# A change to a kernel

A Trainium2 kernel in Tile. Each change is traced through the code before it is run; then its result is given, and at the end why.

## The reference

~~~python
import numpy as np
import jax
import jax.numpy as jnp
def _softmax(x, axis=-1):
    return jax.nn.softmax(x, axis=axis)
def _gelu(x):
    return jax.nn.gelu(x, approximate=True)
def _silu(x):
    return jax.nn.silu(x)
def _sigmoid(x):
    return jax.nn.sigmoid(x)
def _layernorm(x, axis=-1, eps=1e-05):
    m = jnp.mean(x, axis=axis, keepdims=True)
    v = jnp.var(x, axis=axis, keepdims=True)
    return (x - m) / jnp.sqrt(v + eps)
def _scatter_add(tgt, idx, src, axis=0):
    return tgt.at[idx].add(src)
def _segment_sum(src, seg, n):
    return jax.ops.segment_sum(src, seg, n)
kernel_name = 'mk_gnn_preln_d1_gnn_r8_1a4c0d'
def setup_inputs(seed: int=0):
    np.random.seed(seed)
    _w = jnp.asarray
    def _rec_inputs():
        import jax
        import jax.numpy as jnp
        _gk = jax.random.key(seed)
        x = -0.0005121 + 1.001 * jax.random.normal(jax.random.fold_in(_gk, 1), (6250, 64), jnp.float32)
        _s = jax.random.randint(jax.random.fold_in(_gk, 2), (100000,), 0, 6250, jnp.int32)
        _d = jax.random.randint(jax.random.fold_in(_gk, 3), (100000,), 0, 6250, jnp.int32)
        _loop = jnp.arange(6250, dtype=jnp.int32)
        src = jnp.concatenate([_s, _d, _loop])
        dst = jnp.concatenate([_d, _s, _loop])
        _o = jnp.argsort(dst, stable=True)
        src = src[_o]
        dst = dst[_o]
        edge_attr_64 = -8.16379e-05 + 0.999858 * jax.random.normal(jax.random.fold_in(_gk, 12), (206250, 64), jnp.float32)
        return (x, src, dst, edge_attr_64)
    x, src, dst, edge_attr_64 = _rec_inputs()
    def _L0_gnn_setup():
        import jax, jax.numpy as jnp
        import numpy as np
        N_NODES = 6250
        N_EDGES = 200000
        HID = 64
        key = jax.random.key(seed)
        ks = jax.random.split(key, 8)
        node_feat = jax.random.normal(ks[0], (N_NODES, HID), dtype=jnp.float32)
        edge_feat = jax.random.normal(ks[1], (N_EDGES, HID), dtype=jnp.float32)
        src = jax.random.randint(ks[2], (N_EDGES,), 0, N_NODES, dtype=jnp.int32)
        dst = jax.random.randint(ks[3], (N_EDGES,), 0, N_NODES, dtype=jnp.int32)
        s1 = 1.0 / np.sqrt(HID)
        s2 = 1.0 / np.sqrt(2 * HID)
        W1 = jax.random.uniform(ks[4], (HID, 2 * HID), jnp.float32, -s1, s1)
        b1 = jax.random.uniform(ks[5], (2 * HID,), jnp.float32, -s1, s1)
        W2 = jax.random.uniform(ks[6], (2 * HID, HID), jnp.float32, -s2, s2)
        b2 = jax.random.uniform(ks[7], (HID,), jnp.float32, -s2, s2)
        return {'node_feat': node_feat, 'edge_feat': edge_feat, 'src': src, 'dst': dst, 'W1': W1, 'b1': b1, 'W2': W2, 'b2': b2}
    _L0_gnn_all = _L0_gnn_setup()
    _L0_gnn_in = {k: v for k, v in _L0_gnn_all.items() if k in ('W1', 'b1', 'W2', 'b2')}
    del _L0_gnn_all
    return {'x': x, 'src': src, 'dst': dst, 'edge_attr_64': edge_attr_64, 'L0_gnn_W1': _L0_gnn_in['W1'], 'L0_gnn_b1': _L0_gnn_in['b1'], 'L0_gnn_W2': _L0_gnn_in['W2'], 'L0_gnn_b2': _L0_gnn_in['b2']}
def reference(x, src, dst, edge_attr_64, L0_gnn_W1, L0_gnn_b1, L0_gnn_W2, L0_gnn_b2):
    import jax
    import jax.numpy as jnp
    def _L0_gnn_ref(node_feat, edge_feat, src, dst, W1, b1, W2, b2):
        import jax, jax.numpy as jnp
        import numpy as np
        N_NODES = 6250
        N_EDGES = 200000
        HID = 64
        msg = node_feat[src] + edge_feat
        agg = jax.ops.segment_sum(msg, dst, num_segments=node_feat.shape[0])
        h = jax.nn.relu(agg @ W1 + b1)
        return h @ W2 + b2
    h = jnp.maximum(_layernorm(x, axis=-1), 0.0)
    x = x + _L0_gnn_ref(h, edge_attr_64, src, dst, L0_gnn_W1, L0_gnn_b1, L0_gnn_W2, L0_gnn_b2)
    return x
_drawn_inputs = setup_inputs
def setup_inputs(seed=0):
    import zlib
    import numpy as np
    out = dict(_drawn_inputs(seed))
    spreads = {}
    factors = {'L0_gnn_b1': 7.07, 'L0_gnn_b2': 3.761}
    for name, (base, spread) in spreads.items():
        noise = np.random.default_rng([zlib.crc32(name.encode()), seed]).standard_normal(out[name].shape)
        drawn = base * np.exp(spread * noise) if base else spread * noise
        out[name] = jnp.asarray(drawn.astype(out[name].dtype))
    for name, factor in factors.items():
        out[name] = (out[name] * factor).astype(out[name].dtype)
    return out
~~~

## The kernel

This version passes the check below. Parts that the changes do not touch are left out, as marked.

~~~python
import struct
from contextlib import ExitStack
import concourse.bass as bass
import concourse.tile as tile
from concourse import mybir
from concourse.bass import ds
from concourse.masks import make_identity
from concourse._compat import with_exitstack
F32 = mybir.dt.float32
BF16 = mybir.dt.bfloat16
I32 = mybir.dt.int32
I16 = mybir.dt.int16
U8 = mybir.dt.uint8
F8 = mybir.dt.float8e5
F32R = mybir.dt.float32r
AF = mybir.ActivationFunctionType
OP = mybir.AluOpType
AX = mybir.AxisListType
PSUM = bass.MemoryType.PSUM
P = 128
N = 6250
E = 206250
D = 64
HID = 128
EPS = 1e-5
NP = 126
J = 8
G = -(-E // (P * J))
GN = 256
GB = 2
W = 42
CN = 42
JQ = 4
JP = 3
CT = JQ * JP
CE = CT * P
CQ = JP * P
QS = (0, 9, 20, 24)
WQ = 18
QP = 32
assert WQ <= QP and JQ * QP == 128 and QS[-1] + WQ == CN
WR = 64
WR_BITS = 6
ACOLS = N + W + WR
GP = 20
GA = G - GP
EA = GA * P * J
JL = 4
assert (E - (G - 1) * P * J) <= P * JL and J % JL == 0
HI = 49
LO_BITS = 7
DST_BITS = 13
V = 3
SLOTS = 127
NX = 14
BT = 84
BN = V * BT
NW = 23
SB = 3
ST = 6
STEPS = BT // ST
FRESH = 8
# ... lines 63 to 77 stand in the diff
LAST_HOT_AT = (2, 5)
TAKE = 0
PLACE = 3
GROUPS = (1, 3)
LAST_GROUPS = (1, 5)
LAYERS = {11: 2}
LAST_LAYERS = {1: 2, 4: 2, 7: 2}
BY_VECTOR = 24
BTL = 56
PAIR = 2 * ST
WPC = 64
TILES = (NW - 1) * BT + BTL
NWIN = TILES - NX
NS = NWIN * V
IC = -(-NWIN // P)
PC = -(-IC // 2)
FAR = 16383
NC = NS // CN
CV = CN // V
assert NC * CN == NS and BN % CN == 0 and CV * V == CN and NX == CV
RC = P // JQ
NT = -(-NC // RC)
L1 = 256
NR = GN * P * J // L1 // P
Q1 = 64
QA = Q1 + P
assert Q1 % 32 == 0 and Q1 + 96 <= GA < QA
DUMP = N + 2
A8 = 8
WS = 4
WL = 2
WE = 4
MARK = 0x4300
DIGIT_BITS = 0x4200
ONE = 0x3c
TOP = 0x60
HOTS = 3
ROWS = 2
EB = 36
# ... lines 117 to 129 stand in the diff
@with_exitstack
def gnn_kernel(ctx: ExitStack, tc: tile.TileContext, x, src_t, dst_t, dst_g, edge, w1, b1, w2, b2, out):
    nc = tc.nc
    start = [b * BN - (NX * V if b > SB else 0) for b in range(NW)] + [NS]
    while start[-1] < N:
        start.append(min(start[-1] + BN, N))
    NB = len(start) - 1
    pairs = [(start[b + 1] - start[b]) // 2 for b in range(NB)]
    assert max(pairs) == NP and 2 * sum(pairs) == N
    def nodes(b):
        return start[b + 1] - start[b]
    def columns_of_block(b):
        return BN if b < NW - 1 else BTL * V
    def block_of(n):
        b = min(n // STEPS, NW - 1)
        return b, n - b * STEPS
    consts = ctx.enter_context(tc.tile_pool(name="consts", bufs=1))
    dram = ctx.enter_context(tc.tile_pool(name="dram", bufs=1, space=bass.MemoryType.DRAM))
    ps = ctx.enter_context(tc.tile_pool(name="ps", bufs=2, space=PSUM))
    work = ctx.enter_context(tc.tile_pool(name="work", bufs=2))
    small = ctx.enter_context(tc.tile_pool(name="small", bufs=1))
    table = dram.tile([HI * P, D], F32, name="table")
    packed = dram.tile([QA * P * J, 1], I32, name="packed")
    packed_1 = dram.tile([(Q1 + 1) * P * J, 1], I32, name="packed_1")
    agg = consts.tile([P, ACOLS], F32, name="sums")
    h2 = consts.tile([P, HI, 2 * D], F32R, name="h2")
    kq = consts.tile([P, 2, R, 2, 2], BF16, name="kq")
    kv = consts.tile([P, R, 2, 2], BF16, name="kv")
    hotb = consts.tile([P, HOTS, HT, (WS + WL) * A8], I32, name="hotb")
    late = ctx.enter_context(tc.tile_pool(name="late", bufs=1))
    pools = [tc.tile_pool(name=n, bufs=1, reuse_waits="tile") for n in ("lists", "other")]
    pr = pools[0].__enter__()
    order = tc.manual_schedule()
    order.__enter__()
    firsts_i = pr.tile([P, NR], I32, name="firsts_i")
    nc.sync.dma_start(firsts_i.unsqueeze(2), dst_g.rearrange("q h (r k) -> q (h r) k", k=L1)[:, :, 0:1])
    src = pr.tile([P, GA * J], I32, name="src")
    dstn = pr.tile([P, 2, P * J], I32, name="dstn")
    dst_rows = dst_g.rearrange("q h k -> (q h) k")
    nc.scalar.dma_start(src[:, :Q1 * J], src_t[:, :Q1 * J])
    nc.sync.dma_start(dstn[:Q1 + 1, 0], dst_rows[:Q1 + 1])
    firstp_i = pr.tile([1, GP + GA % 2], I32, name="firstp_i")
    nc.scalar.dma_start(firstp_i.rearrange("o (q h k) -> o q h k", h=2, k=1),
                        dst_g[GA // 2:G // 2, :, 0:1].unsqueeze(0))
    xl = consts.tile([P, HI, D], F32, tag="x", name="xl")
    nc.gpsimd.memset(xl[:, HI - 1, :], 0.0)
    thirds = [(0, 16), (16, 32), (32, HI)]
    def load_x(k, queue):
        h0, h1 = thirds[k]
        h1 = min(h1, HI - 1)
        queue.dma_start(xl[:, h0:h1, :], x[h0 * P:h1 * P, :].rearrange("(h l) d -> l h d", l=P))
    nc.sync.dma_start(xl[:N % P, HI - 1, :], x[N - N % P:, :])
    load_x(0, nc.sync)
    load_x(1, nc.sync)
    zero = small.tile([P, 1], F32, name="zero")
    nc.vector.memset(zero, 0.0)
    starts = small.tile([1, NT * RC], F32, name="starts")
    nc.vector.memset(starts, 0.0)
    ones = consts.tile([P, P], F32, name="ones")
    nc.vector.memset(ones, 1.0)
    onesb = small.tile([P, P], BF16, name="onesb")
    nc.vector.memset(onesb, 1.0)
    minus = pr.tile([P, P], BF16, name="minus")
    nc.vector.memset(minus, -1.0)
    root = small.tile([P, 1], F32, name="root")
    nc.scalar.activation(root, zero, AF.Sqrt)
    srcl = pr.tile([P, 2, P, J], I32, name="srcl")
    for part, z in ((srcl[Q1:Q1 + 32, 0], zero[Q1:Q1 + 32]), (srcl[96:, 1], zero[96:])):
        nc.scalar.activation(part.rearrange("q p j -> q (p j)"), z.to_broadcast([32, P * J]), AF.Copy,
                             bias=float(FAR << DST_BITS))
    HW = V * P
    iota_hw = pr.tile([P, IC + 1], F32, name="iota_hw")
    nc.gpsimd.iota(iota_hw, pattern=[[HW, IC + 1]], base=0, channel_multiplier=0,
                   allow_small_or_imprecise_dtypes=True)
    iota_v = pr.tile([P, P], F32, name="iota_v")
    nc.gpsimd.iota(iota_v, pattern=[[V, P]], base=-HW, channel_multiplier=0,
                   allow_small_or_imprecise_dtypes=True)
    nfirst = small.tile([P, IC], F32, name="nfirst")
    nc.gpsimd.iota(nfirst, pattern=[[HW, IC]], base=0, channel_multiplier=V,
                   allow_small_or_imprecise_dtypes=True)
# ... lines 210 to 223 left out
    for k, of in enumerate((1.0 - W, 0.5, WQ - 0.5)):
# ... lines 225 to 287 left out
    def gather(rows, source, index, op=OP.bypass):
# ... lines 289 to 300 left out
    def seek(i0, n):
        for i in range(i0, i0 + n):
            nc.scalar.activation(agg[:, junk_at:junk_at + L1 // 2].bitcast(BF16), rows_of[i], AF.Sign,
                                 bias=nhalf[:, i:i + 1], accum_out=first[:, i, 1:2])
    def place(i0, n):
        to = first[:, i0:i0 + n, 0]
        nc.vector.scalar_tensor_tensor(to, first[:, i0:i0 + n, 1], -0.5, middle[:, i0:i0 + n],
                                       op0=OP.mult, op1=OP.add)
        nc.vector.tensor_tensor(first_i[:, i0:i0 + n], to, limit[:, i0:i0 + n], op=OP.min)
# ... lines 310 to 365 left out
    def chunk_turn(t):
        relq = known.pop(("n", t)).rearrange("r (p k) -> r k p", k=JP)
        pt = ps.tile([P, JP, P], F32, tag="po", name="pdst", bufs=1)
        for k in range(JP):
            nc.tensor.transpose(pt[:, k, :], relq[:, k, :], ident)
        nc.scalar.activation(rel[:, t * RC:(t + 1) * RC].rearrange("p c q k -> p (c q) k"),
                             pt.rearrange("p k r -> p r k"), AF.Copy)
# ... lines 373 to 425 left out
        runs = [(0, own, BN), (own, BN, own)]
# ... lines 427 to 498 left out
    def norm_h(k):
        h0, h1 = thirds[k]
        nc.vector.scalar_tensor_tensor(xh[:, h0:h1], xh[:, h0:h1], 0.0, wide(rs, h0, h1), op0=OP.max, op1=OP.mult)
        nc.sync.dma_start(table.rearrange("(l h) d -> l h d", l=P)[:, h0:h1, :], xh[:, h0:h1])
# ... lines 503 to 554 left out
    seek(0, 2)
    norm_var(0)
    place(0, 2)
    norm_center(2)
    norm_var(1)
    seek(2, 2)
# ... lines 561 to 563 left out
    seek(4, 3)
# ... lines 565 to 578 left out
        part, of = slice(e * P * JL // J, (e + 1) * P * JL // J), slice((G - 1) * J + e * JL, (G - 1) * J + (e + 1) * JL)
# ... lines 580 to 707 left out
        of = fl[:, 2:4, :].rearrange("p a i -> p i a")
# ... lines 709 to 717 left out
        pick, of, one = flags["pick"], flags["of"], flags["one"]
# ... lines 719 to 775 left out
        of = work.tile([P, EB, 2, WE], BF16, name="of", bufs=1)
# ... lines 777 to 789 left out
        at, of = codes[j * HT // EB]
# ... lines 791 to 807 left out
        of = pc.bitcast(U8).rearrange("p (m h k) -> p h m k", h=WPC, k=4)
# ... lines 809 to 822 left out
    after = consts.tile([P, HI * D], F32, tag="x", name="after")
# ... lines 824 to 904 left out
        slot, b0 = next((slot, b0) for b0, b1, slot in kept if b0 <= bs[0] and bs[-1] < b1)
        return xs[slot][:pairs[bs[0]], bs[0] - b0:bs[-1] + 1 - b0]
    def mlp_add(bs):
        po = outs.pop(bs)
        for of, i in alike(bs):
            y = rows_of_x(of)
            nc.vector.tensor_tensor(y, po[:pairs[of[0]], i:i + len(of)], y, op=OP.add)
    def mlp_store(bs):
        stored.update(bs)
        for of, _ in alike(bs):
            nc.sync.dma_start(out[start[of[0]]:start[of[-1] + 1], :].rearrange("(b p k) d -> p b k d", b=len(of), k=2),
                              rows_of_x(of))
    parts_of = {}
    rows_of_h = {}
    def load_h(g):
        parts_of[g] = work.tile([P, J, D], F32, name="pfeat", bufs=ROWS)
        n = tiles_of(g)
        rows = edge[g * P * J:g * P * J + P * n, :].rearrange("(p e j) d -> e p (j d)", e=J // n, j=n)
        for e in range(J // n):
            nc.sync.dma_start(parts_of[g][e * P * n // J:(e + 1) * P * n // J, :n].rearrange("p j d -> p (j d)"),
                              rows[e])
    queue = []
    pool = [0.0]
    def fetch_h(g):
        if g >= G:
            return
        rows_of_h[g] = work.tile([P, J, D], F32, name="hrows", bufs=ROWS)
        for j in range(tiles_of(g)):
            queue.append((GATHER_US, lambda j=j: gather(
                rows_of_h[g][:, j, :], table[:, :], src_p[:, (g - GA) * J + j:(g - GA) * J + j + 1])))
        queue.append((0.0, lambda: fetched.setdefault(g, pool[0])))
    fetched = {}
    left = [1e9]
    def pool_until(us):
        while queue and pool[0] <= us and (left[0] > 0 or queue[0][0] == 0.0):
            cost, f = queue.pop(0)
            pool[0] += cost
            left[0] -= cost > 0.0
            f()
    def open_gathers(b):
        nc.gpsimd.tensor_copy(root[0:1], by_node[b][0:1, 0:1])
        left[0] = QUIET_GATHERS
        pool[0] = max(pool[0], clock((b + 1) * STEPS) + LAND_US)
    def add_rows(g):
        n = tiles_of(g)
        to = parts_of[g][:, :n]
        nc.vector.tensor_tensor(to, to, rows_of_h.pop(g)[:, :n], op=OP.add)
        fetch_h(g + ROWS)
    def features_h(g):
        read_bases(g, 1)
        sum_group(g, parts_of.pop(g))
        if g + ROWS < G:
            load_h(g + ROWS)
    fetch_pair(0)
    for g in range(GA, GA + 2):
        load_h(g)
    for i in range(7, IC):
        fetch_row(i)
    norm_scale()
    for f in unpack_pair(0):
        f()
    turn(0, P, columns(0))
    place(2, 5)
    src_merge(1)
    everything = packed.rearrange("(q k) o -> q (k o)", k=P * J)
    nc.sync.dma_start(everything[Q1:], dstn[:, 1])
    nc.sync.dma_start(everything[:Q1], dstn[:Q1, 0])
    chunk_starts(0, 2 * RC, "pc", 2)
    encode(0)
    rows_of_tiles(0)
    chunk_rows(0, 2 * RC)
    chunk_quarters(0, 2)
    chunk_numbers()
    pools[0].__exit__(None, None, None)
    ring = ctx.enter_context(pools[1]).tile([P, HI, (STEPS + FRESH) * SC], F32R, name="ring")
    def first_loads():
        src_hi = late.tile([P, GP * J], I32, tag="part", name="src_hi")
        table_rows(src_p, src_hi)
        load(0)
    before = {
# ... lines 985 to 999 stand in the diff
        90: [lambda: chunk_quarters(2, NT)],
        93: [lambda: chunk_columns(2, NT)],
        95: [lambda: chunk_index(2, NT)],
        100: [lambda: outside(0), lambda: outside(1)],
        (NW - 1) * STEPS + 8: [limits],
        (NW - 1) * STEPS + 9: [limits_found],
    }
    for k, n in enumerate(CLEARS):
        before.setdefault(n, []).append(lambda k=k: clear(k, len(CLEARS)))
    for n in range(2 * RP):
        before.setdefault(106 + 14 * n, []).append(lambda n=n: inside_rel(n))
    for k in range(3):
        before.setdefault(SPLITS[k], []).append(lambda k=k: split_upper(k))
        before.setdefault(SPLITS[k] + 1, []).append(lambda k=k: split_lower(k))
    for n, f in zip(SECOND, (second_ends, second_flags, second_ranks, second_picks, second_words, second_found, second_fetch)):
        before.setdefault(n, []).append(f)
    def deadline(c):
        return c // EB * EB // ST - EB // ST + AHEAD - 1
    turns = {}
    tops = {}
    def encoded(n):
        return ((n - AHEAD) * ST // EB + 2) * EB
    def unpack_later(n, f):
        fs = []
        before.setdefault(n, []).append(lambda: fs.extend(f()))
        for k in range(4):
            before.setdefault(n + k, []).append(lambda k=k: fs[k]())
    def turn_later(n, i, p, cols):
        for k, f in TURN:
            (turns if f in "kv" else tops).setdefault(n + k, []).append(
                {"k": lambda: turn_keys(i, p), "v": lambda: turn_values(i, p), "0": lambda: key_copies(i, 0, cols),
                 "1": lambda: key_copies(i, 1, cols), "p": lambda: value_powers(i, cols)}[f])
    for i in range(1, IC):
        c0, c1 = columns(i)[0][2], columns(i)[-1][2] + columns(i)[-1][1] - columns(i)[-1][0]
        n = min((n for n in range(deadline(c0) + 1 - TURN[-1][0]) if n % STEPS in (TURNS if i > 2 else (6,) if i < 2 else (2,)) and c1 - R <= encoded(n)),
                key=lambda n: (i > 2 and TURNS.index(n % STEPS), -n))
        if i > 1 and i % 2 == 0:
            k = 9 if i > 2 else 4
            before.setdefault(max(n - k - 16, 3), []).append(lambda i=i: i > 2 and queue.insert(
                0, (WORDS_US * 2, lambda: fetch_pair(i))))
            unpack_later(n - k, lambda i=i: unpack_pair(i))
        assert n <= (NW - 1) * STEPS + 7
        turn_later(n, i, P, columns(i))
    n = 37
    assert n + TURN[-1][0] <= deadline(SX)
    unpack_later(n - 4, lambda: unpack(2 * PC, 1, NX, second_b, NX, after[:, :3 * 2 * 2 * P // 2].bitcast(I16)
                                       .rearrange("p (a b c s) -> p a b c s", a=3, b=2, c=2)))
    turn_later(n, 2 * PC, NX, [(0, NX, SX)])
    for t in range(1, NT):
        n = 78 + 14 * t
        before.setdefault(n, []).append(lambda t=t: t > 1 and queue.insert(0, (GATHER_US, lambda: fetch_dst(t))))
        n = 48 if t == 1 else 87 + 14 * t
        before.setdefault(n, []).append(lambda t=t: chunk_nodes(t))
        before.setdefault(n + 2 + (t > 1), []).append(lambda t=t: chunk_turn(t))
    def clock(n):
        return n * HEAD_US if n < STEPS else STEPS * HEAD_US + (n - STEPS) * STEP_US
    for g in range(len(kept)):
        n = 50 + 4 * g if g < 2 else 94 if kept[g][2] == 2 else XB * g * STEPS + 10
        before.setdefault(n, []).append(lambda g=g: residual(g))
        before.setdefault(min(n + 12, NSTEP - 1), []).append(lambda g=g: add_b2(g))
    ready = []
    queued = set()
    layer_of = {}
    for m in range(NB):
        layer_of[m] = (m // 2 * 2, m // 2 * 2 + 1) if m < NW - 3 else (m,)
    made_ready = set()
    def now_ready(m, first=False):
        made_ready.add(m)
        bs = layer_of[m]
        if all(b in made_ready for b in bs):
            ready.insert(len([x for x in ready if first and x[0] < bs[0]]) if first else len(ready), bs)
    later = {}
    def at_step(step, f, *a):
        later.setdefault(step, []).append(lambda: f(*a))
    def mlp(m, n, late):
        for k, f in zip((0, late, late + 1, late + 2), (mlp_hidden, mlp_product, mlp_add, mlp_store)):
            at_step(n + k, f, m)
    for b in range(NW):
        n = b * STEPS
        for u, at_c, at_h in zip(of_block[b], FIRST_CHUNKS if b == 0 else CHUNKS if b < NW - 1 else LAST_CHUNKS,
                                 FIRST_HOT_AT if b == 0 else HOT_AT if b < NW - 1 else LAST_HOT_AT):
            at_step(n + at_h, chunk_hot, u)
            for c in range(units[u][2]):
                at_step(n + at_c[c], chunk_sum, u, c)
        if b < NW - 1:
            at_step(n + STEPS + (TAKE if b else FIRST_TAKE), take_sums, b)
            at_step(n + STEPS + (TAKE if b else FIRST_TAKE), open_gathers, b)
            for u in of_block[b]:
                at_step(n + STEPS + (PLACE if b else FIRST_PLACE), chunk_place, u)
    h_next = added = GA
    def add_later(n):
        upto = h_next
        def f():
            add_sums()
            for m in range(NW, NB):
                if min(start[m + 1] + 30, N) * (E / N) <= upto * P * J and m not in queued:
                    queued.add(m)
                    now_ready(m)
        at_step(n, f)
    assert len(PART) == FRESH + 1
    for n in range(NSTEP):
        b, s = block_of(n)
        for f in tops.get(n, []) + before.get(n, []):
            f()
        if n % 2:
            count(n)
        if n % (HT // ST) == 0:
            rows_of_tiles(n // (HT // ST) + 1)
        if n % (EB // ST) == AHEAD and n // (EB // ST) * EB + EB < TILES:
            encode(n // (EB // ST) + 1)
        if b and 1 <= s < FRESH:
            products(b - 1, PART[s], PART[s + 1])
        if b and s == FRESH:
            add_products(b - 1)
            if b - 1 > SB:
                now_ready(b - 1)
        if n in SECONDS:
            k = SECONDS.index(n)
            add_seconds(2 * k)
            if 2 * k + 2 >= NX:
                for m in range(SB + 1):
                    now_ready(m, True)
        of = LAYERS if b < NW - 1 else LAST_LAYERS
        if s in of and ready:
            mlp(ready.pop(0), n, of[s])
# ... lines 1125 to 1131 stand in the diff
                group_hot(h_next)
                at_step(n + 2, features_h, h_next)
                h_next += 1
                add_later(n + 5)
            if n == 3:
                pool[0] = clock(n - 1) + OPENING_US
            pool_until(clock(n) + LAND_US)
    left[0] = 1e9
    pool_until(2 * NSTEP * STEP_US)
    for n in sorted(later):
        for f in later[n]:
            f()
    add_sums()
    b = NW - 1
    take_sums(b)
    early = [m for m in ready if m[0] < NW]
    late_layers = sorted((m,) for m in range(NW, NB) if m not in queued or (m,) in ready)
    rest = range(h_next, G)
    for g in rest[:GB]:
        group_hot(g)
    for g in range(added, min(h_next + ROWS, G)):
        add_rows(g)
        pool_until(1e9)
    def last_group(g):
        add_sums()
        if g >= h_next + GB:
            group_hot(g)
        features_h(g)
        if g + ROWS < G:
            add_rows(g + ROWS)
            pool_until(1e9)
    done = [0]
    slot = {}
    def fill(n):
        z = min(done[0] + n, HI)
        if z > done[0]:
            products(b, done[0], z)
        done[0] = z
    def hidden(m):
        slot[m] = len(slot) % 3
        mlp_hidden(m, slot[m])
    def output(m):
        mlp_product(m, slot[m])
        mlp_add(m)
        mlp_store(m)
    def layers_of(ms):
        for m, ahead in zip(ms, [None] + ms):
            if ahead is not None:
                fill(4)
            hidden(m)
            if ahead is not None:
                output(ahead)
        if ms:
            fill(6)
            output(ms[-1])
    fill(6)
    if early:
        hidden(early[0])
        fill(6)
    for u in of_block[b]:
        chunk_place(u)
    if early:
        output(early[0])
    layers_of(early[1:])
    for g in rest:
        fill(2)
        last_group(g)
    if rest:
        fill(8)
    add_sums()
    layers_of(late_layers)
    fill(HI)
    add_products(b)
    hidden((b,))
    output((b,))
    for g in range(GA, G):
        assert done_at[g] <= 31 * (g - GA) + NEED_P, (g, done_at[g], 31 * (g - GA) + NEED_P)
    order.__exit__(None, None, None)
    odd = nc.values_load(odd_i, min_val=0, max_val=4)
    with tc.If(odd > 0):
# ... lines 1212 to 1303 left out
~~~

## The check

Each version is built for the chip and then run in the instruction-level simulator with its race detector on. The run must end, and the outputs must be finite and agree with the reference within bounds. A version can fail by a data race, a semaphore race, a deadlock, NaN or inf, wrong values, a read of memory that it has not written, or a refusal by the build. The simulator fills memory that was never written with NaN and refuses most reads of bytes that still belong to an earlier tile. Tile gives a tile its slot at its first write; tiles of one tag take their slots in the order in which the code first writes them, while other ready work may be reordered; a deadlock over slots is found when the kernel is built.

## Change 1, to the kernel above

~~~diff
--- before.py
+++ after.py
@@ -63,15 +63,16 @@
 SC = ST * V
 TURNS = (13, 8, 3)
 TURN = ((0, "k"), (1, "0"), (2, "1"), (2, "v"), (3, "p"))
-SPLITS = (8, 12, 15)
-CLEARS = (61, 47, 33, 19, 17)
-SECOND = (19, 20, 21, 22, 23, 24, 24)
+SPLITS = (8, 14, 16)
+CLEARS = (61, 47, 41, 33, 29)
+SECOND = (23, 24, 25, 26, 27, 28, 28)
 PART = (0, 0, 12, 12, 24, 24, 36, 36, HI)
 CHUNKS = ((9, 9), (11, 11), (13, 13))
 FEATS = 6
 FIRST_CHUNKS = ((13, 13), (15, 15), (16, 16))
 FIRST_HOT_AT = (9, 11, 14)
-FIRST_TAKE = 3
+FIRST_ADD = 23
+FIRST_TAKE = 5
 FIRST_PLACE = 6
 LAST_CHUNKS = ((4, 4), (8, 8))
 HOT_AT = (3, 6, 10)
@@ -117,13 +118,13 @@
 HT = 18
 R = 7 * EB
 assert EB % HT == 0 and HT % ST == 0 and 32 * WS == P and 32 * WL >= HI and STEPS % 2 == 0 and FRESH % 2 == 0
-HEAD_US = 1.7
+HEAD_US = 1.4
 STEP_US = 1.04
 GATHER_US = 1.3
 WORDS_US = 1.7
 LAND_US = 4.0
 NEED_P = N - 31 * GP - 6
-OPENING_US = 8.0
+OPENING_US = 10.0
 QUIET_GATHERS = 8
 def four_bytes(byte):
     return struct.unpack("<f", bytes([byte] * 4))[0]
@@ -985,15 +986,16 @@
         1: [lambda: norm_h(0)],
         2: [lambda: chunk_columns(0, 2), lambda: chunk_index(0, 2), lambda: fetch_dst(0), lambda: fetch_dst(1),
             lambda: fetch_pair(2), lambda: [fetch_h(g) for g in range(GA, GA + ROWS)]],
-        3: [first_loads, lambda: norm_h(1), lambda: norm_h(2)],
+        3: [first_loads],
+        6: [lambda: chunk_turn(0), lambda: norm_h(1)],
+        7: [lambda: norm_h(2)],
         4: [lambda: load(1)],
         5: [lambda: load(2), lambda: chunk_nodes(0)],
-        6: [lambda: chunk_turn(0)],
-        10: [lambda: seek(7, 2)],
-        12: [lambda: seek(9, 2)],
-        14: [lambda: seek(11, 2)],
-        16: [lambda: seek(13, IC - 13)],
-        18: [lambda: place(7, IC - 7)],
+        12: [lambda: seek(7, 2)],
+        15: [lambda: seek(9, 2)],
+        18: [lambda: seek(11, 2)],
+        20: [lambda: seek(13, IC - 13)],
+        22: [lambda: place(7, IC - 7)],
         13: [find_groups],
         87: [lambda: chunk_starts(2 * RC, NC)],
         89: [lambda: chunk_rows(2 * RC, NC)],
@@ -1125,7 +1127,7 @@
         for f in later.pop(n, []) + turns.pop(n, []):
             f()
         if n >= 3:
-            if added in parts_of and fetched.get(added, 1e9) + LAND_US <= clock(n):
+            if n >= FIRST_ADD and added in parts_of and fetched.get(added, 1e9) + LAND_US <= clock(n):
                 add_rows(added)
                 added += 1
             if s in (GROUPS if b < NW - 1 else LAST_GROUPS) and h_next < added:
~~~

### Trace

1. The diff, in order.
 - `SPLITS` goes to (8, 14, 16), which dates the writes of `h2`. `CLEARS` goes to (61, 47, 41, 33, 29), which dates the clears. `SECOND` goes to 23..28.
 - `FIRST_ADD = 23` is new, and `FIRST_TAKE` goes 3 to 5 (`take_sums(0)`, `open_gathers(0)`).
 - `HEAD_US` becomes 1.4 and `OPENING_US` becomes 10.0. They decide at which step gathers from `table` are emitted.
 - `norm_h(1)` and `norm_h(2)` move from step 3 to 6 and 7. The late seeks move from 10..16 to 12..20, and `place(7, ...)` from 18 to 22.
 - `add_rows` gains the guard `n >= FIRST_ADD`.

2. Gathers against the table. `norm_h(k)` writes a third of `table`; each `gather(... table[:, :] ...)` may read any row. Could a gather be emitted before step 7? `fetch_h` at step 2 only appends lambdas to `queue`. `pool_until` is under `n >= 3`. At n=3, `pool[0] = clock(2) + 10 = 2.8 + 10 = 12.8`, and the bound is 4.2 + 4 = 8.2, so nothing goes. At n=6 the bound is 8.4 + 4 = 12.4, still below 12.8. At n=7 it is 9.8 + 4 = 13.8, so the first gather is emitted there. `before[7]` runs at the top of that trip, so all thirds are written earlier in program order, and Tile tracks the DRAM tile. The margin is one step, but it holds. With the old numbers, 3.4 + 8 = 11.4 first passes at n=5, after step 3.

3. Index source: `first_loads` runs `table_rows` on `src_p` at step 3, ahead of step 7.

4. The dict literal: keys 6 and 7 stand before 4 and 5. A repeated key would drop a list; 1, 2, 3, 6, 7, 4, 5, 12, 15, 18, 20, 22, 13, 87.. are all distinct. Iteration uses `before.get(n)`, so literal order is irrelevant. `chunk_turn(0)` at 6 still follows `chunk_nodes(0)` at 5.

5. `h2`. Thirds are (0,16), (16,32), (32,49). Splits run at 8/9, 14/15 and 16/17, each after its `norm_h` at 1, 6, 7. Products of block 0: `PART[1], PART[2]` = 0..12 at n=15; 12..24 at n=17; 24..36 at n=19; 36..49 at n=21. The second third is complete at 15 and needed at 17; the last is complete at 17 and needed at 19. Both `before` calls precede `products` in a trip.

6. `xl` and `after` share tag "x" with one slot. If `xh` is held in it, does `after` get written before `split_lower(2)` at 17? The visible writer through `after` is the unpack at 33, and the second-window steps move from 19 to 23. The definition of `xh` is left out. The old last split read was 16, so the gap to the second steps grows from 3 to 6.

7. Junk in `agg`. `seek` dumps its elementwise output at `junk_at`, 128 float columns. The last seek is at 20, the first clear (k=4) at 29, then 33: every clear follows every seek, as before (16 against 17). Now `take_sums(0)` at 19 precedes the seek at 20, while it was 17 after 16. Would the junk hit block 0's columns? `junk_at` and `clear` are left out. A junk region that is later cleared cannot be block 0, whose sums are taken at 19, placed at 20 and added at 22, and must survive the clear at 29. The junk is therefore harmless if it lies in the cleared part.

8. Clears against the late groups. `fetched[GA]` = 12.8 + 8·1.3 = 23.2, plus 4 = 27.2. `clock(n) = 19.6 + 1.04(n-14)` reaches it at n=22; the guard makes it 23. s is then 9, so `group_hot` waits for s=1, n=29; `features_h` comes at 31 and `add_sums` at 34. Clears 29 and 33 precede 34. The second group ends the first 16 gathers, at 33.6, plus 4 = 37.6, reached at n=32. It is hot at 43 and added at 48, behind clears 41 and 47. With the old constants groups began at 17 and 29, with adds at 22 and 34, against clears 17, 19 and 33. Clear (k=2) at 41 has only the first group's add before it, which the old order also had before k=2.

9. Gather budget. By n=18, 12 gathers are emitted (bound 27.76). `open_gathers(0)` at 19 sets `left` to 8: four finish group two, and up to four can begin the group queued at 23. The next opening is at n=28. Front-inserted `fetch_pair(i)` has 16 steps before `unpack_pair(i)`, and an opening falls every 14. `fetch_dst(2)` at 106 is needed at 115; step 112 opens. `open_gathers` sets `pool[0]` to at least `clock((b+1)*14) + 4`, equal to the step's bound, and 8·1.3 = 10.4 is under 14·1.04 = 14.56, so it does not run ahead.

10. Fewer groups may finish inside the main loop. The tail takes `rest = range(h_next, G)` and handles any length: it hots `rest[:GB]`, adds rows up to `h_next + ROWS`, then continues in `last_group`. `hrows` and `pfeat` have two buffers; `fetch_h(g + ROWS)` follows the read of slot g, and `load_h(g + ROWS)` follows `sum_group(g)`. No slot waits on a later instruction. Layers m >= NW become ready only through `upto`. The assertion on `done_at` has its setter left out. Blocks before the last end at start[22] = 22·252 - 42 = 5502, below `NEED_P` = 5624, so slipping groups need not break it.

11. First block timing. Chunk sums of block 0 end at 16; take is 19, place 20, `add_products(0)` 22, next chunk sum 23. Order is kept. `by_node[0]` is presumably made by take before `open_gathers`, registered in that order.

12. Seek and place: the last seek at 20 precedes `place(7, ...)` at 22, which precedes `second_ends` at 23. `second_fetch` at 28 precedes the unpack at 33 and the turn at 37. No new operand kind or tile appears, so engine rules and space are untouched.

13. The forecast is a pass. The riskiest new access is the first gather of `table` rows, closed by `pool_until(clock(n) + LAND_US)` holding it to n=7, after `norm_h(2)`. What remains open is the unseen position of the junk and the unseen `done_at` rule.

Verdict before the run: it passes the check (chance of passing: 77 in 100).

### Result

The version passed the check.

## Why change 1 passed

A near version produced NaN or inf:

~~~text
NonfiniteError: table_69 has 2816 nan elements, 34.375% of the runs that the gather moves
~~~

From that version to this one:

~~~diff
--- before.py
+++ after.py
@@ -125,5 +125,5 @@
 LAND_US = 4.0
 NEED_P = N - 31 * GP - 6
-OPENING_US = 9.0
+OPENING_US = 10.0
 QUIET_GATHERS = 8
 def four_bytes(byte):
~~~

The risk is a gather that is emitted before all of `table` has been written. The diff moves `norm_h(1)` to step 6 and `norm_h(2)` to step 7, and gathers pass `pool_until(clock(n) + LAND_US)` from step 3 on. With `OPENING_US = 10.0`, `pool[0]` becomes 2.8 + 10 = 12.8. Step 6 allows 8.4 + 4 = 12.4, so none goes. Step 7 allows 13.8, and `before[7]` has already run `norm_h(2)` in that trip.

The near version had 9.0, which gives 11.8. Step 5 allows 11.0 and step 6 allows 12.4, so one gather goes at step 6, after `norm_h(1)` and before `norm_h(2)`. The third 32 to 49 is then unwritten: 17 of every 49 rows. The message counts 2816 NaN of 128 · 64 = 8192 elements, which is 44 of 128 rows, or 34.375%, close to 17/49 = 34.7% for random indices.

The deciding rule comes from the code and the checker: dependencies follow program order, so a read traced before the write gets no wait for it, and unwritten memory holds NaN. The old kernel wrote all thirds by step 3, while its first gather came at step 5.

On a chip. No chip run of this version is shown, and a pass in the simulator leaves that open.

The trace in hindsight. The forecast was right. Step 2 decided it: 12.8 against 12.4 at step 6 and 13.8 at step 7, all of which recount correctly.

Step 9 is false where it says `open_gathers` sets `pool[0]` to at least a value "equal to the step's bound": for b = 0 the call comes at n=19, where that value is 23.6 and the bound is 28.8. The budget argument survives.

Step 6 rested on the unseen definition of `xh`, step 7 on the unseen `junk_at` and `clear`, step 10 on the unseen `done_at`, and step 11 on a "presumably". The pass settles these for the checker.

To carry over. When a change delays writes to a gathered table while emission times come from a cost formula, compute the first step at which a gather is emitted and check that every part of the table is written earlier in program order.
